# A change to a kernel

A Trainium2 kernel in raw Bass. Each change is traced through the code before it is run; then its result is given, and at the end why.

## The inputs

From the reference program:

~~~python
kernel_name = 'mk_flamingo_gated_d2_seqx_r8_593f73'
~~~

The reference program's inputs, by name, type and shape:

~~~text
x: float32 [16, 128, 128]
ctx_1024: float32 [16, 77, 128]
fside_BxS2_0: float32 [16, 77]
g_xattn: float32 [2]
g_ffn: float32 [2]
L0_xattn_W_out: float32 [128, 128]
L0_xattn_b_out: float32 [128]
L0_ffn_expert_sel: float32 [16, 128]
L0_ffn_keys: float32 [16, 128, 32]
L0_ffn_values: float32 [16, 32, 128]
L0_ffn_route_scale: float32 [1]
L1_xattn_Wq: float32 [128, 1024]
L1_xattn_Wk: float32 [128, 1024]
L1_xattn_Wv: float32 [128, 1024]
L1_xattn_Wo: float32 [1024, 128]
L1_ffn_Wg: float32 [8, 128]
L1_ffn_W1: float32 [8, 128, 512]
L1_ffn_b1: float32 [8, 512]
L1_ffn_W2: float32 [8, 512, 128]
L1_ffn_b2: float32 [8, 128]
~~~

## The kernel

This version passes the check below. Parts that the changes do not touch are left out, as marked.

~~~python
from collections import namedtuple
from contextlib import ExitStack
import numpy as np
import concourse.bass as bass
from concourse import mybir
ALU = mybir.AluOpType
ACT = mybir.ActivationFunctionType
AX = mybir.AxisListType
F32 = mybir.dt.float32
F32R = mybir.dt.float32r
BF16 = mybir.dt.bfloat16
U32 = mybir.dt.uint32
P = 128
EPS = 1e-5
BIG = float(1 << 20)
def gated_layers_kernel(nc, t, out):
    NB, NQ, D = t["x"].shape[1], t["x"].shape[0], t["x"].shape[2]
    NK = t["ind"].shape[0]
    NH = t["wqT"].shape[0] * t["wqT"].shape[1] // 64
    HD = 64
    NE0 = t["selT"].shape[1]
    H0 = t["keys"].shape[1]
    ES = H0 // NE0
    TOPK0 = 4
    NE = t["wgT"].shape[1]
    HID = t["w1"].shape[2]
    MC = HID // P
    T = NB * NQ
    CAP = int(round(2 * T * 1.05 / NE))
    ST = -(-CAP // P)
    TAIL = CAP - (ST - 1) * P
    HALF = CAP // 2
    RW = D + 4
    HCUT = [0, 5, 10, 16]
    GB = 4
    GN = GB * NK
    assert NQ == D == P and NH == 16 and CAP % 2 == 0
    ctx = ExitStack()
    with ctx:
        def sb(name, shape, dt=F32):
            return ctx.enter_context(nc.sbuf_tensor(name, shape, dt))
        def sem(name):
            return ctx.enter_context(nc.semaphore(name))
        x_sb = sb("x_sb", [P, NB, D])
        res = sb("res", [P, NB, D])
        G = sb("G", [P, NB, NH * NK])
        ctxT = sb("ctxT", [P, NB * NK])
        ctx_split = sb("ctx_split", [P, 2, NB * NK], F32R)
        wv_hi = sb("wv_hi", [P, NH * HD], F32R)
        wv_lo = sb("wv_lo", [P, NH * HD], F32R)
        m_hi = sb("m_hi", [P, NH * P], F32R)
        m_lo = sb("m_lo", [P, NH * P], F32R)
        stage = sb("stage", [P, 4, NH * HD])
# ... lines 54 to 56 left out
        vals = sb("vals", [P, H0 // P, D])
        wo = sb("wo", [P, NH * HD // P, D])
# ... lines 59 to 62 left out
        gates = sb("gates", [P, 5])
        tg = sb("tg", [P, 4])
        valg = sb("valg", [P, 1])
        ident = sb("ident", [P, P])
        ones_bf = sb("ones_bf", [P, P], BF16)
        before = sb("before", [P, P], BF16)
# ... lines 69 to 130 left out
        cut = [0]
        def over_g(n):
            a = cut[0]
            cut[0] += n
            assert cut[0] <= NB * NH * NK
            return g_flat[:, a:a + n]
# ... lines 137 to 142 left out
        YS = ((0, 2), (2, ST - 1), (ST - 1, ST))
# ... lines 144 to 147 left out
        banks = [ctx.enter_context(nc.psum_tensor(f"bank{n}", [P, 512], F32)) for n in range(8)]
        B0, B1, B2, B3, B4, B5, B6, B7 = banks
        slots_dram = nc.dram_tensor("slots", [NE * CAP, RW], F32, kind="Internal").ap()
        names = """ld_m ld_ctx ld_gates ld_wv ld_x ld_w ld_b2 consts tanh_ready xb_ready m_mm m_hi_ready m_lo_ready
        ctx_split wv_hi_ready wv_split g_mm g_act g_dve scaled
        st0 st1 st2 st3 mv0 mv1 mv2 mv3 ve0 ve1 ve2 ve3 rs0 rs1 rs2 rs3 xn0 xn1 xn2 xn3
        xn0_t xn1_t xn2_t xn3_t xnT0 xnT1 xnT2 xnT3
        ctA_ready s0_mm nm0_ready p0_ready v0_mm v0_ready ri0_ready p0_t p0T_ready o0_mm x1_ready
# ... lines 156 to 164 left out
        S = namedtuple("Semaphores", names)(*[sem(n) for n in names])
        block = ctx.enter_context(nc.Block())
        LAG = 5
        Batches = namedtuple("Batches", "i l n0 n1 n2 n3 n4")
        def at(eng, s, n):
            if not isinstance(n, int) or n > 0:
                eng.wait_ge(s, n)
        def own_wait(eng):
            eng.wait_ge(S.consts, 1)
        def pipeline(eng, step):
            def batches(i):
                if not isinstance(i, int):
                    return Batches(i, *[i - k for k in range(LAG + 1)])
                return Batches(i, *[i - k if 0 <= i - k < NB else None for k in range(LAG + 1)])
            for i in range(LAG + 1):
                step(batches(i))
            with eng.Fori(LAG + 2, NB + 1) as i:
                step(batches(i - 1))
            for i in range(NB, NB + LAG):
                step(batches(i))
        def bank_read(pe, n, *readings):
            for s, per, nth, place, ago in readings:
                b = n.i - 1 - place - ago
                if not isinstance(b, int) or 0 <= b < NB:
                    pe.wait_ge(s, per * b + nth)
                    return
        def cols(n, w):
            return bass.ds(n * w, w) if not isinstance(n, int) else slice(n * w, n * w + w)
        def one(n):
            return bass.ds(n, 1) if not isinstance(n, int) else slice(n, n + 1)
        def row_of(tensor, n):
            return tensor[:, one(n), :].rearrange("p o d -> p (o d)")
        @block.sync
        def _(sp):
            sp.dma_start(stage[:, 0, :], t["wqT"].rearrange("p m d -> p (m d)")).then_inc(S.ld_m, 16)
            sp.dma_start(stage[:, 1, :], t["wkT"].rearrange("p m d -> p (m d)")).then_inc(S.ld_m, 16)
            sp.dma_start(ctxT[:, :], t["ctxT"]).then_inc(S.ld_ctx, 16)
            sp.dma_start(x_sb[:, :, :], t["x"]).then_inc(S.ld_x, 16)
            for g, at_g in ((t["g_xattn"], 0), (t["g_ffn"], 2), (t["rscale"], 4)):
                n = g.shape[1]
                sp.dma_start(gates[:, at_g:at_g + n], g.broadcast_to([P, n])).then_inc(S.ld_gates, 16)
            sp.dma_start(bout[:, :], t["bout"].broadcast_to([P, D])).then_inc(S.ld_gates, 16)
            sp.dma_start(stage[:, 2, :], t["wv"]).then_inc(S.ld_wv, 16)
# ... lines 208 to 219 left out
            def step(n):
                if n.n0 is not None:
                    at(sp, S.s0_mm, n.n0)
                    at(sp, S.v0_mm, n.n0)
                    sp.dma_start(ctA[:, :], t["ctxT"][:, cols(n.n0, NK)]).then_inc(S.ctA_ready, 16)
                if n.n2 is not None:
                    at(sp, S.v1_mm, 2 * n.n2)
                    sp.dma_start(ctD[:, :, :].bitcast(F32), ctx_split[:, :, cols(n.n2, NK)].bitcast(F32)).then_inc(S.ctD_ready, 16)
                if n.n4 is not None:
                    sp.wait_ge(S.x3_ready, n.n4 + 1)
                    sp.dma_start(out[cols(n.n4, P), :], row_of(res, n.n4)).then_inc(S.out_rows, 16)
            sp.wait_ge(S.ctx_split, 2)
            pipeline(sp, step)
            def load(e, n):
                at(sp, S.xeT_mm, e - 1)
                at(sp, S.tok_conv, e - 1)
                if isinstance(e, int):
                    lo = slice(e * CAP, e * CAP + (ST - 1) * P)
                    hi = slice(e * CAP + (ST - 1) * P, (e + 1) * CAP)
                else:
                    lo = bass.ds(e * CAP, (ST - 1) * P)
                    hi = bass.ds(e * CAP + (ST - 1) * P, TAIL)
                sp.dma_start(xe[n][:, 0:ST - 1, :],
                             slots_dram[lo, :].rearrange("(s p) c -> p s c", p=P)).then_inc((S.xe_load0, S.xe_load1)[n], 16)
                sp.dma_start(xe[n][0:TAIL, ST - 1, :], slots_dram[hi, :]).then_inc((S.xe_load0, S.xe_load1)[n], 16)
            def weights(e, n):
                at(sp, S.y_mm, 3 * (e - 1))
                sp.dma_start(w1_sb[n], t["w1"][one(e), :, :].rearrange("o p h -> p (o h)")).then_inc((S.w_load0, S.w_load1)[n], 16)
                sp.dma_start(w2_sb[n], t["w2"][one(e), :, :, :].rearrange("o p m d -> p (o m) d")).then_inc((S.w_load0, S.w_load1)[n], 16)
# ... lines 249 to 265 left out
        def _(pool):
# ... lines 267 to 283 left out
            pool.affine_select(out=before[:, :], in_=ones_bf[:, :], compare_op=ALU.is_gt, fill=0.0, base=0,
                               pattern=[[1, P]], channel_multiplier=-1).then_inc(S.consts, 1)
            pool.wait_ge(S.tanh_ready, 1)
            pool.tensor_scalar(bout[:, :], bout[:, :], tg[:, 0:1], None, ALU.mult).then_inc(S.xb_ready, 1)
            pool.wait_ge(S.xb_ready, 1)
            pool.wait_ge(S.ld_x, 16)
            pool.tensor_tensor(res[:, :, :], x_sb[:, :, :], bout[:, None, :].broadcast_to([P, NB, D]),
                               ALU.add).then_inc(S.xb_ready, 1)
            pool.wait_ge(S.mv0, 1)
            pool.tensor_tensor(ve0[:, :], mv0[:, :, 1], eps[:, :].broadcast_to([P, NB]), ALU.add).then_inc(S.ve0, 1)
            pool.wait_ge(S.ve0, 1)
            pool.tensor_tensor(rs0[:, :], ve0[:, :], mhalf[:, :].broadcast_to([P, NB]), ALU.pow).then_inc(S.rs0, 1)
            pool.tensor_tensor(valg[:, :], tg[:, 2:3], gates[:, 4:5], ALU.mult).then_inc(S.scaled, 1)
            pool.wait_ge(S.scaled, 1)
            pool.wait_ge(S.ld_w, 16 * 8)
            pool.tensor_scalar(vals[:, :, :], vals[:, :, :], valg[:, :], None, ALU.mult).then_inc(S.scaled, 1)
            pool.wait_ge(S.ld_wv, 16)
            pool.tensor_copy(wv_hi[:, :], stage[:, 2, :]).then_inc(S.wv_hi_ready, 1)
            pool.wait_ge(S.wv_hi_ready, 1)
            pool.tensor_tensor(wv_lo[:, :], stage[:, 2, :], wv_hi[:, :].bitcast(F32), ALU.subtract).then_inc(S.wv_split, 1)
            pool.tensor_scalar(wo[:, :, :], wo[:, :, :], tg[:, 1:2], None, ALU.mult).then_inc(S.scaled, 1)
            def rstd(k, n):
                at(pool, [S.xn0, S.xn1, S.xn2, S.xn3][k], n)
                pool.wait_ge([S.ve0, S.ve1, S.ve2, S.ve3][k], n + 1)
                pool.tensor_tensor(rs[k][:, :], ve[k][:, :], mhalf[:, :], ALU.pow).then_inc([S.rs0, S.rs1, S.rs2, S.rs3][k], 1)
            def var_eps(k, n):
                pool.wait_ge([S.mv0, S.mv1, S.mv2, S.mv3][k], n + 1)
                pool.tensor_tensor(ve[k][:, :], mv[k][:, 1:2], eps[:, :], ALU.add).then_inc([S.ve0, S.ve1, S.ve2, S.ve3][k], 1)
            def step(n):
                if n.n2 is not None:
                    at(pool, S.v1_ready, 2 * n.n2)
                    pool.tensor_copy(indD[:, :], ind[:, one(n.n2)]).then_inc(S.indD_ready, 1)
                if n.n1 is not None:
                    var_eps(2, n.n1)
                if n.n4 is not None:
                    at(pool, S.sc0_done, 16 * n.n4)
                    at(pool, S.sc1_done, 16 * n.n4)
                    pool.tensor_copy(rows[:, :, D:D + 1], token[:, one(n.n4)][:, None, :].broadcast_to([P, 2, 1])).then_inc(S.tok_ready, 1)
                if n.n1 is not None:
                    rstd(2, n.n1)
                if n.n2 is not None:
                    pool.wait_ge(S.ri1_ready, n.n2 + 1)
                    at(pool, S.p1_t, 4 * n.n2)
                    pool.tensor_tensor(p1n[:, :, :], p1[:, :, :], ri1[:, :, None].broadcast_to([P, NH, NK]),
                                       ALU.mult).then_inc(S.p1n_ready, 1)
                if n.n0 is not None:
                    var_eps(1, n.n0)
                    rstd(1, n.n0)
                if n.n4 is not None:
                    k = 1 + n.n4
                    pool.wait_ge(S.pos_ready, k)
                    pool.wait_ge(S.carry_ready, k)
                    at(pool, S.sidx_ready, n.n4)
                    pool.tensor_tensor(slot[:, :, :], pos[:, :, :], sgn[:, :, :], ALU.mult).then_inc(S.slot_a, 1)
                    pool.wait_ge(S.slot_a, k + 1)
                    pool.tensor_tensor(pos[:, 1, :], pos[:, 1, :], carry[:, 0, :], ALU.add).then_inc(S.slot_c, 1)
                    pool.tensor_tensor(slot[:, :, :], slot[:, :, :], slot0[:, :, :], ALU.add).then_inc(S.slot_b, 1)
                    own_wait(pool)
                    pool.wait_ge(S.slot_c, k)
                    pool.tensor_scalar(over[:, :, :], pos[:, :, :], float(CAP), BIG, ALU.is_ge, ALU.mult).then_inc(S.slot_d, 1)
                    pool.wait_ge(S.slot_b, k)
                    pool.wait_ge(S.slot_d, k)
                    pool.tensor_tensor(slot[:, :, :], slot[:, :, :], over[:, :, :], ALU.add).then_inc(S.slot_e, 1)
                    pool.wait_ge(S.slot_e, k)
                    pool.tensor_tensor(slot[:, :, :], slot[:, :, :], oh[:, :, :], ALU.mult).then_inc(S.slot_f, 1)
                    own_wait(pool)
                    pool.wait_ge(S.sidx_ready, k)
                    pool.wait_ge(S.cw_ready, k)
                    pool.wait_ge(S.tok_ready, k)
                    if isinstance(n.n4, int) and n.n4 == 0:
                        pool.wait_ge(S.init_rows, 32 * NE)
                    for c, done in ((0, S.sc0_done), (1, S.sc1_done)):
                        pool.indirect_dma_start(slots_dram, bass.IndirectOffsetOnAxis(ap=sidx[:, c:c + 1], axis=0),
                                                rows[:, c, :], None, bounds_check=NE * CAP - 1,
                                                oob_is_err=False).then_inc(done, 16)
                if n.n3 is not None:
                    var_eps(3, n.n3)
                    rstd(3, n.n3)
# ... lines 362 to 364 left out
            def bias(e, n):
                at(pool, S.h_ready, 2 * MC * (e - 1))
                pool.tensor_copy(b1e[n][:, :], b1[:, cols(e, MC)]).then_inc(S.b1_ready, 1)
# ... lines 368 to 392 left out
        def _(pe):
# ... lines 394 to 401 left out
            pe.wait_ge(S.m_lo_ready, 8)
            pe.wait_ge(S.ctx_split, 2)
            def g_group(g):
                for h in range(NH):
                    k = NH // 2 * g + h // 2
                    at(pe, S.g_act if h % 2 == 0 else S.g_dve, k - 3)
                    c = cols(g, GN)
                    w = slice(P * h, P * h + P)
                    dst = banks[h % 8][:, 0:GN]
                    pe.matmul(dst, m_hi[:, w], ctx_split[:, 0, c], start=True, stop=False)
                    pe.matmul(dst, m_hi[:, w], ctx_split[:, 1, c], start=False, stop=False)
                    pe.matmul(dst, m_lo[:, w], ctx_split[:, 0, c], start=False, stop=True).then_inc(S.g_mm, 1)
            g_group(0)
            with pe.Fori(1, NB // GB) as g:
                g_group(g)
            pe.wait_ge(S.g_act, NB // GB * NH // 2)
            pe.wait_ge(S.g_dve, NB // GB * NH // 2)
            pe.wait_ge(S.scaled, 3)
            pe.wait_ge(S.wv_split, 1)
            pe.wait_ge(S.consts, 1)
            pe.wait_ge(S.ld_w, 16 * 8)
            def context(bank, heads):
                for h in heads:
                    mm = pe.matmul(bank[HD * (h % 2):HD * (h % 2) + HD, P * (h // 2 % 4):P * (h // 2 % 4) + P],
                                   v1[:, HD * h:HD * h + HD], p1T[:, P * h:P * h + P], start=True, stop=True)
                return mm
            def values(j, bank):
                c = slice(512 * j, 512 * j + 512)
                pe.matmul(bank[0:NK, :], ctD[:, 0, :], wv_hi[:, c], start=True, stop=False)
                pe.matmul(bank[0:NK, :], ctD[:, 0, :], wv_lo[:, c], start=False, stop=False)
                pe.matmul(bank[0:NK, :], ctD[:, 1, :], wv_hi[:, c], start=False, stop=True).then_inc(S.v1_mm, 1)
            def scores(j, n, bank):
                a, b = HCUT[j] * NK, HCUT[j + 1] * NK
                pe.matmul(bank[:, 0:b - a], xnT[2][:, :], row_of(G, n)[:, a:b], start=True, stop=True).then_inc(S.s1_mm, 1)
            def probs_t(j, bank):
                for h in range(4 * j, 4 * j + 4):
                    mm = pe.transpose(bank[0:NK, P * (h % 4):P * (h % 4) + P], p1n[:, h, :], ident[:, :])
                mm.then_inc(S.p1_t, 1)
            def step(n):
                if n.n0 is not None:
                    pe.wait_ge(S.xn0, n.n0 + 1)
                    at(pe, S.hw_ready, n.n0)
                    pe.transpose(B1[:, 0:P], xn[0][:, :], ident[:, :]).then_inc(S.xn0_t, 1)
                if n.n3 is not None:
                    pe.wait_ge(S.v1_ready, 2 * n.n3 + 2)
                    pe.wait_ge(S.p1T_act, 2 * n.n3 + 2)
                    context(B5, range(8, 12))
                if n.n0 is not None:
                    pe.wait_ge(S.ctA_ready, 16 * n.n0 + 16)
                    at(pe, S.x2_ready, n.n0)
                    pe.matmul(B0[0:NK, 0:D], ctA[:, :], woutT[:, :], start=True, stop=True).then_inc(S.v0_mm, 1)
                    pe.wait_ge(S.xnT0, n.n0 + 1)
                    pe.matmul(B1[:, 0:NK], xnT[0][:, :], ctA[:, :], start=True, stop=True).then_inc(S.s0_mm, 1)
                if n.n2 is not None:
                    pe.wait_ge(S.ctD_ready, 16 * n.n2 + 16)
                    bank_read(pe, n, (S.x3_ready, 1, 1, 3, 1), (S.p1_exp, 3, 1, 1, 1), (S.v1_ready, 2, 1, 2, 1))
                    values(0, B2)
# ... lines 459 to 462 left out
                if n.n0 is not None:
                    pe.wait_ge(S.v0_ready, n.n0 + 1)
                    pe.wait_ge(S.p0_ready, n.n0 + 1)
                    pe.transpose(B0[0:NK, 0:P], p0[:, :], ident[:, :]).then_inc(S.p0_t, 1)
                if n.n3 is not None:
                    pe.wait_ge(S.p1T_dve, 2 * n.n3 + 2)
                    context(B5, range(12, 16)).then_inc(S.pv_mm, 1)
                if n.n4 is not None:
                    pe.wait_ge(S.xnT3, n.n4 + 1)
                    pe.matmul(B3[:, 0:NE], xnT[3][:, :], wgT[:, :], start=True, stop=True).then_inc(S.rg_mm, 1)
                if n.n0 is not None:
                    pe.wait_ge(S.p0T_ready, n.n0 + 1)
                    pe.matmul(B0[:, 0:D], p0T[:, :], v0[:, :], start=True, stop=True).then_inc(S.o0_mm, 1)
                if n.n1 is not None:
                    pe.wait_ge(S.xn2, n.n1 + 1)
                    bank_read(pe, n, (S.p0_ready, 1, 1, 0, 0), (S.hw_ready, 1, 1, 0, 1), (S.carry_ready, 1, 1, 4, 1),
                              (S.xnT2, 1, 1, 1, 1))
# ... lines 480 to 483 left out
                if n.n1 is not None:
                    pe.wait_ge(S.xnT2, n.n1 + 1)
                    bank_read(pe, n, (S.v1_ready, 2, 1, 2, 0), (S.x3_ready, 1, 1, 3, 1), (S.p1_exp, 3, 1, 1, 1))
                    scores(0, n.n1, B2)
# ... lines 488 to 493 left out
                if n.n4 is not None:
# ... lines 495 to 498 left out
                    pe.matmul(B1[:, 0:2 * NE], before[:, :], ohf, start=True, stop=True)
                    pe.matmul(B1[:, 2 * NE:4 * NE], ones_bf[:, :], ohf, start=True, stop=True).then_inc(S.pos_mm, 1)
                if n.n0 is not None:
                    pe.wait_ge(S.xn1, n.n0 + 1)
                    pe.transpose(B0[:, 0:P], xn[1][:, :], ident[:, :]).then_inc(S.xn1_t, 1)
                if n.n2 is not None:
                    bank_read(pe, n, (S.p1T_dve, 2, 2, 2, 1))
                    probs_t(1, B6)
                if n.n0 is not None:
                    pe.wait_ge(S.xnT1, n.n0 + 1)
                    pe.matmul(B0[:, 0:NE0], xnT[1][:, :], selT[:, :], start=True, stop=True).then_inc(S.r0_mm, 1)
                    bank_read(pe, n, (S.carry_ready, 1, 1, 4, 0), (S.xnT2, 1, 1, 1, 0), (S.p0_ready, 1, 1, 0, 0))
                    pe.matmul(B1[:, :], xnT[1][:, :], keys[:, :], start=True, stop=True).then_inc(S.h0_mm, 1)
                if n.n1 is not None:
                    bank_read(pe, n, (S.v1_ready, 2, 2, 2, 0), (S.p1_exp, 3, 3, 1, 1))
                    scores(2, n.n1, B4)
                if n.n2 is not None:
# ... lines 516 to 522 left out
                if n.n3 is not None:
                    pe.wait_ge(S.cT_act, n.n3 + 1)
                    bank_read(pe, n, (S.p1_exp, 3, 1, 1, 0), (S.v1_ready, 2, 1, 2, 0), (S.x3_ready, 1, 1, 3, 1))
                    for m in range(4):
# ... lines 527 to 529 left out
                    for m in range(H0 // P):
                        mm = pe.transpose(B0[:, P * m:P * m + P], hw[:, P * m:P * m + P], ident[:, :])
                    mm.then_inc(S.hw_t, 1)
                if n.n3 is not None:
                    pe.wait_ge(S.cT_dve, n.n3 + 1)
                    for m in range(4, 8):
                        mm = pe.matmul(B2[:, 0:D], cT[:, m, :], wo[:, m, :], start=False, stop=m == 7)
                    mm.then_inc(S.o1_mm, 1)
                if n.n0 is not None:
                    pe.wait_ge(S.hwT_ready, n.n0 + 1)
                    for m in range(H0 // P):
                        mm = pe.matmul(B0[:, 0:D], hwT[:, P * m:P * m + P], vals[:, m, :], start=m == 0, stop=m == H0 // P - 1)
                    mm.then_inc(S.y0_mm, 1)
                if n.n2 is not None:
                    pe.wait_ge(S.p1T_act, 2 * n.n2 + 1)
                    context(B3, range(0, 4)).then_inc(S.pv_mm, 1)
            pipeline(pe, step)
            def columns(e, n):
                pe.wait_ge((S.xe_load0, S.xe_load1)[n], 16 * (e - n) + 32)
                at(pe, S.xeT_act, e)
                at(pe, S.xeT_dve, e)
                at(pe, S.yb_ready, 3 * (e - 1))
                for s in range(ST):
                    k = P if s < ST - 1 else TAIL
                    mm = pe.transpose(banks[s // 4][:, P * (s % 4):P * (s % 4) + k], xe[n][0:k, s, 0:D], ident[0:k, 0:k])
                mm.then_inc(S.xeT_mm, 1)
            def hidden(e, n):
                pe.wait_ge((S.w_load0, S.w_load1)[n], 16 * (e - n) + 32)
                pe.wait_ge(S.xeT_act, e + 1)
                pe.wait_ge(S.xeT_dve, e + 1)
                for m in range(MC):
                    for j in range(2):
                        k = 2 * m + j
                        at(pe, S.h_ready, 2 * MC * e + k - 3)
                        pe.matmul(banks[2 + k % 4][:, 0:HALF], w1_sb[n][:, P * m:P * m + P],
                                  xeT[n][:, HALF * j:HALF * j + HALF], start=True, stop=True).then_inc(S.h_mm, 1)
# ... lines 566 to 578 left out
            def expert(e, n):
                columns(e + 1, 1 - n)
                y_rows(e, n)
                hidden(e + 1, 1 - n)
# ... lines 583 to 590 left out
        def _(act):
            for q in range(4):
                act.wait_ge(S.m_mm, q + 1)
                for o in range(2):
                    dst = m_hi[:, :].rearrange("p (h d) -> p h d", d=P)[:, 4 * q + o:4 * q + o + 3:2, :]
                    act.copy(dst, banks[q + 4 * o][:, 0:2 * P].rearrange("p (h d) -> p h d", d=P)).then_inc(S.m_hi_ready, 1)
            act.wait_ge(S.ld_gates, 16 * 4)
            act.activation(tg[:, :], gates[:, 0:4], ACT.Tanh, bias=0.0).then_inc(S.tanh_ready, 1)
            def g_group(g):
                for h in range(0, NH, 2):
                    act.wait_ge(S.g_mm, NH * g + h + 1)
                    dst = G[:, cols(g, GB), NK * h:NK * h + NK]
                    act.copy(dst, banks[h % 8][:, 0:GN].rearrange("p (b k) -> p b k", k=NK)).then_inc(S.g_act, 1)
            g_group(0)
            with act.Fori(1, NB // GB) as g:
                g_group(g)
            def step(n):
                if n.n0 is not None:
                    act.wait_ge(S.xn0_t, n.n0 + 1)
                    at(act, S.s0_mm, n.n0)
                    act.mul(xnT[0][:, :], B1[:, 0:P], float(D) ** -0.5).then_inc(S.xnT0, 1)
                if n.n3 is not None:
                    act.wait_ge(S.pv_mm, 2 * n.n3 + 1)
                    at(act, S.o1_mm, n.n3)
                    act.copy(cT[:, 0:4, :], B3[:, :].rearrange("p (m q) -> p m q", q=NQ)).then_inc(S.cT_act, 1)
                if n.n0 is not None:
                    act.wait_ge(S.v0_mm, n.n0 + 1)
                    at(act, S.o0_mm, n.n0)
                    act.activation(v0[:, :], B0[0:NK, 0:D], ACT.Copy, scale=tg[0:NK, 0:1]).then_inc(S.v0_ready, 1)
                    act.wait_ge(S.nm0_ready, n.n0 + 1)
                    at(act, S.p0_t, n.n0)
                    at(act, S.ri0_ready, n.n0)
                    act.activation(p0[:, :], B1[:, 0:NK], ACT.Exp, bias=nm0[:, :], accum_out=sum0[:, :]).then_inc(S.p0_ready, 1)
                if n.n4 is not None:
                    act.wait_ge(S.xn3_t, n.n4 + 1)
                    act.copy(xnT[3][:, :], B3[:, 0:P]).then_inc(S.xnT3, 1)
                if n.n0 is not None:
                    act.wait_ge(S.p0_t, n.n0 + 1)
                    act.copy(p0T[:, :], B0[0:NK, 0:P]).then_inc(S.p0T_ready, 1)
                if n.n2 is not None:
                    act.wait_ge(S.v1_mm, 2 * n.n2 + 1)
                    act.wait_ge(S.indD_ready, n.n2 + 1)
                    at(act, S.pv_mm, 2 * n.n2 - 1 if not isinstance(n.n2, int) or n.n2 > 0 else 0)
                    act.activation(v1[:, 0:512], B2[0:NK, :], ACT.Copy, scale=indD[:, :]).then_inc(S.v1_ready, 1)
                if n.n1 is not None:
                    act.wait_ge(S.xn2_t, n.n1 + 1)
                    at(act, S.s1_mm, 3 * n.n1)
                    act.mul(xnT[2][:, :], B1[:, 0:P], float(HD) ** -0.5).then_inc(S.xnT2, 1)
# ... lines 639 to 643 left out
                if n.n2 is not None:
                    act.wait_ge(S.v1_mm, 2 * n.n2 + 2)
                    at(act, S.pv_mm, 2 * n.n2)
                    act.activation(v1[:, 512:1024], B4[0:NK, :], ACT.Copy, scale=indD[:, :]).then_inc(S.v1_ready, 1)
                if n.n0 is not None:
                    act.wait_ge(S.xn1_t, n.n0 + 1)
                    at(act, S.h0_mm, n.n0)
                    act.copy(xnT[1][:, :], B0[:, 0:P]).then_inc(S.xnT1, 1)
                    act.wait_ge(S.r0_mm, n.n0 + 1)
                    at(act, S.er1_ready, n.n0)
                    act.activation(er[:, :], B0[:, 0:NE0], ACT.Exp, bias=0.0, scale=-1.0).then_inc(S.er_ready, 1)
                def softmax_exp(j, bank):
                    act.wait_ge(S.nm1_ready, 3 * n.n1 + 1 + j)
                    if j == 0:
                        at(act, S.p1n_ready, n.n1)
                    for h in range(HCUT[j], HCUT[j + 1]):
                        c = NK * (h - HCUT[j])
                        last = act.activation(p1[:, h, :], bank[:, c:c + NK], ACT.Exp, bias=nm1[:, h:h + 1],
                                              accum_out=sum1[:, h:h + 1])
                    last.then_inc(S.p1_exp, 1)
# ... lines 664 to 666 left out
                if n.n2 is not None:
                    act.wait_ge(S.p1_t, 4 * n.n2 + 1)
                    at(act, S.pv_mm, 2 * n.n2 - 1 if not isinstance(n.n2, int) or n.n2 > 0 else 0)
                    act.copy(p1T[:, 0:512], B5[0:NK, :]).then_inc(S.p1T_act, 1)
                    act.wait_ge(S.p1_t, 4 * n.n2 + 3)
                    at(act, S.pv_mm, 2 * n.n2)
                    act.copy(p1T[:, 1024:1536], B7[0:NK, :]).then_inc(S.p1T_act, 1)
                if n.n0 is not None:
                    act.wait_ge(S.hw_t, n.n0 + 1)
                    at(act, S.y0_mm, n.n0)
                    act.copy(hwT[:, :], B0[:, :]).then_inc(S.hwT_ready, 1)
                if n.n1 is not None:
                    softmax_exp(2, B4)
            pipeline(act, step)
            act.activation(eps_gelu[:, :], eps[:, :], ACT.Gelu, bias=0.0)
            def expert(e, n):
                act.wait_ge(S.xeT_mm, e + 1)
                act.copy(xeT[n][:, 0:512], banks[0][:, :]).then_inc(S.xeT_act, 1)
                for m in range(MC):
                    for j in range(2):
                        k = 2 * m + j
                        act.wait_ge(S.h_mm, 2 * MC * e + k + 1)
                        at(act, S.y_mm, 3 * (e - 1))
                        act.wait_ge(S.b1_ready, e + 1)
                        act.activation(hT[n][:, m, HALF * j:HALF * j + HALF], banks[2 + k % 4][:, 0:HALF], ACT.Gelu,
                                       bias=b1e[n][:, m:m + 1]).then_inc(S.h_ready, 1)
# ... lines 693 to 698 left out
        def _(dve):
# ... lines 700 to 711 left out
            def g_group(g, with_stats=False):
                for h in range(1, NH, 2):
                    if with_stats:
                        for b in (h - 1, h):
                            own_wait(dve)
                            dve.wait_ge(S.ld_x, 16)
                            dve.bn_stats(st0[:, b, :], x_sb[:, b, :]).then_inc(S.st0, 1)
                    dve.wait_ge(S.g_mm, NH * g + h + 1)
                    dst = G[:, cols(g, GB), NK * h:NK * h + NK]
                    dve.tensor_copy(dst, banks[h % 8][:, 0:GN].rearrange("p (b k) -> p b k", k=NK)).then_inc(S.g_dve, 1)
            g_group(0, True)
            for b in range(NB):
                own_wait(dve)
                dve.wait_ge(S.st0, b + 1)
                last = dve.bn_aggr(mv0[:, b, :], st0[:, b, :])
            last.then_inc(S.mv0, 1)
            with dve.Fori(1, NB // GB) as g:
                g_group(g)
            dve.wait_ge(S.xb_ready, 2)
            dve.wait_ge(S.rs0, 1)
            def stats(k, n, ready):
                own_wait(dve)
                dve.wait_ge(ready, n + 1)
                dve.bn_stats(st[k][:, :], row_of(res, n)).then_inc([S.st0, S.st1, S.st2, S.st3][k], 1)
            def mean_var(k, n):
                own_wait(dve)
                dve.wait_ge([S.st0, S.st1, S.st2, S.st3][k], n + 1)
                at(dve, [S.ve0, S.ve1, S.ve2, S.ve3][k], n)
                dve.bn_aggr(mv[k][:, :], st[k][:, :]).then_inc([S.mv0, S.mv1, S.mv2, S.mv3][k], 1)
            def normed(k, n, dst, reader):
                dve.wait_ge([S.rs0, S.rs1, S.rs2, S.rs3][k], n + 1)
                at(dve, reader, n)
                dve.tensor_scalar(dst, row_of(res, n), mv[k][:, 0:1], rs[k][:, :], ALU.subtract,
                                  ALU.mult).then_inc([S.xn0, S.xn1, S.xn2, S.xn3][k], 1)
            def row_max(j, n, bank):
                nh = HCUT[j + 1] - HCUT[j]
                dve.wait_ge(S.s1_mm, 3 * n + 1 + j)
                at(dve, S.p1_exp, 3 * n - 2 + j if not isinstance(n, int) or n > 0 else 0)
                dve.tensor_reduce(nm1[:, HCUT[j]:HCUT[j + 1]], bank[:, 0:nh * NK].rearrange("p (h k) -> p h k", k=NK), AX.X,
                                  ALU.max, negate=True).then_inc(S.nm1_ready, 1)
            def step(n):
                if n.n2 is not None:
                    dve.wait_ge(S.p1_exp, 3 * n.n2 + 3)
                    at(dve, S.p1n_ready, n.n2)
                    dve.reciprocal(ri1[:, :], sum1[:, :]).then_inc(S.ri1_ready, 1)
                if n.n4 is not None:
# ... lines 758 to 761 left out
                    x3 = res[:, one(n.n4), :].broadcast_to([P, 2, D])
                    dve.tensor_scalar(rows[:, :, 0:D], x3, mv[3][:, 0:1], rs[3][:, :], ALU.subtract, ALU.mult).then_inc(S.xn3, 1)
                if n.n0 is not None:
                    dve.wait_ge(S.s0_mm, n.n0 + 1)
# ... lines 766 to 835 left out
                if n.n0 is not None:
# ... lines 837 to 859 left out
                    dve.scalar_tensor_tensor(out=hw[:, :].rearrange("p (e s) -> p e s", s=ES),
                                             in0=B1[:, :].rearrange("p (e s) -> p e s", s=ES), scalar=0.0,
                                             in1=w0[:, :, None].broadcast_to([P, NE0, ES]), op0=ALU.max,
                                             op1=ALU.mult).then_inc(S.hw_ready, 1)
                if n.n1 is not None:
                    row_max(2, n.n1, B4)
                if n.n2 is not None:
                    dve.wait_ge(S.p1_t, 4 * n.n2 + 4)
                    at(dve, S.pv_mm, 2 * n.n2)
                    dve.tensor_copy(p1T[:, 1536:2048], B6[0:NK, :]).then_inc(S.p1T_dve, 1)
                if n.n3 is not None:
                    dve.wait_ge(S.o1_mm, n.n3 + 1)
                    dve.tensor_tensor(row_of(res, n.n3), B2[:, 0:D], row_of(res, n.n3), ALU.add).then_inc(S.x3_ready, 1)
                    stats(3, n.n3, S.x3_ready)
                    mean_var(3, n.n3)
                if n.n0 is not None:
                    dve.wait_ge(S.y0_mm, n.n0 + 1)
                    dve.tensor_tensor(row_of(res, n.n0), B0[:, 0:D], row_of(res, n.n0), ALU.add).then_inc(S.x2_ready, 1)
                    stats(2, n.n0, S.x2_ready)
                    mean_var(2, n.n0)
            pipeline(dve, step)
            dve.wait_ge(S.ld_b2, 16)
            def slots_in(e, n):
                dve.wait_ge(S.xeT_mm, e + 1)
                dve.tensor_copy(xeT[n][:, 512:CAP], banks[1][:, 0:TAIL]).then_inc(S.xeT_dve, 1)
                at(dve, S.add_done, 16 * ST * (e - 1))
                dve.tensor_copy(tok_u[n][:, 0:ST - 1], xe[n][:, 0:ST - 1, D])
                dve.tensor_copy(tok_u[n][0:TAIL, ST - 1:ST], xe[n][0:TAIL, ST - 1, D:D + 1])
                dve.tensor_copy(gate_e[n][:, 0:ST - 1, :], xe[n][:, 0:ST - 1, D + 1:D + 2])
                dve.tensor_copy(gate_e[n][0:TAIL, ST - 1, :], xe[n][0:TAIL, ST - 1, D + 1:D + 2]).then_inc(S.tok_conv, 1)
            def rows_out(e, n):
                for j, (a, b) in enumerate(YS):
                    k = P if j < 2 else TAIL
                    yj = ye[n][0:k, a:b, :]
                    dve.wait_ge(S.y_mm, 3 * e + 1 + j)
                    dve.tensor_tensor(yj, (banks[6], banks[7], banks[1])[j][0:k, 0:D * (b - a)].rearrange("p (s d) -> p s d", d=D),
                                      b2[0:k, one(e), :].broadcast_to([k, b - a, D]), ALU.add).then_inc(S.yb_ready, 1)
                    if j > 0:
                        dve.wait_ge(S.tok_conv, e + 1)
                        dve.wait_ge(S.yb_ready, 3 * e + 1 + j)
                        dve.tensor_tensor(yj, yj, gate_e[n][0:k, a:b, :].broadcast_to([k, b - a, D]),
                                          ALU.mult).then_inc((S.yw1_ready, S.yw2_ready)[j - 1], 1)
# ... lines 902 to 910 left out
def kernel(x, ctx_1024, fside_BxS2_0, g_xattn, g_ffn, L0_xattn_W_out, L0_xattn_b_out, L0_ffn_expert_sel, L0_ffn_keys,
# ... lines 912 to 916 left out
    NB, NQ, D = x.shape
    E, _, H = L1_ffn_W1.shape
# ... lines 919 to 943 left out
    for name, a in lay.items():
        arrays[f"in_{name}"] = np.ascontiguousarray(a)
        t[name] = nc.dram_tensor(f"in_{name}", a.shape, mybir.dt.from_np(a.dtype), kind="ExternalInput").ap()
    pad = -(-int(round(2 * NB * NQ * 1.05 / E)) // P) * P
    out = nc.dram_tensor("out", (NB * NQ + pad, D), F32, kind="ExternalOutput").ap()
# ... lines 949 to 952 left out
~~~

## The check

Each version is built for the chip and then run in the instruction-level simulator with its race detector on. The run must end, and the outputs must be finite and agree with the reference within bounds. A version can fail by a data race, a semaphore race, a deadlock, NaN or inf, wrong values, a read of memory that it has not written, or a refusal by the build. The simulator fills memory that was never written with NaN and refuses most reads of bytes that still belong to an earlier tile. The race detector takes semaphore waits and drains, with what follows from them, as order. Queue order serves between TensorE's matmuls and transposes, except in the row-tile case below; on another engine it does not order a compute instruction's write after an earlier compute instruction's read, whatever the distance. It also counts as data races, when nothing orders them, two engines on one PSUM bank and 32-partition quadrant, reads included; two matmuls from different row tiles of one tiling mode into one bank and quadrant; and two Pool instructions in which different Q7 cores both read or both write the same 16 partitions, the cores being counted from each operand's start partition. A wait on an engine's compute instruction covers its earlier compute instructions. Most reads of SBUF or PSUM bytes last written under another tensor's name are refused, padding included.

## Change 1, to the kernel above

~~~diff
--- before.py
+++ after.py
@@ -34,6 +34,9 @@
     HCUT = [0, 5, 10, 16]
     GB = 4
     GN = GB * NK
+    G_FIRST = 2
+    G_FILL = {1: (2, 1, 6, 1, 5, 1, 0), 2: (2, 1, 6, 1, 5, 1, 0)}
+    assert sum(map(sum, G_FILL.values())) == (NB // GB - G_FIRST) * NH
     assert NQ == D == P and NH == 16 and CAP % 2 == 0
     ctx = ExitStack()
     with ctx:
@@ -149,7 +152,7 @@
         B0, B1, B2, B3, B4, B5, B6, B7 = banks
         slots_dram = nc.dram_tensor("slots", [NE * CAP, RW], F32, kind="Internal").ap()
         names = """ld_m ld_ctx ld_gates ld_wv ld_x ld_w ld_b2 consts tanh_ready xb_ready m_mm m_hi_ready m_lo_ready
-        ctx_split wv_hi_ready wv_split g_mm g_act g_dve scaled
+        ctx_split wv_hi_ready wv_split g_mm g_act g_dve gf_mm gf_act scaled
         st0 st1 st2 st3 mv0 mv1 mv2 mv3 ve0 ve1 ve2 ve3 rs0 rs1 rs2 rs3 xn0 xn1 xn2 xn3
         xn0_t xn1_t xn2_t xn3_t xnT0 xnT1 xnT2 xnT3
         ctA_ready s0_mm nm0_ready p0_ready v0_mm v0_ready ri0_ready p0_t p0T_ready o0_mm x1_ready
@@ -188,6 +191,12 @@
                 if not isinstance(b, int) or 0 <= b < NB:
                     pe.wait_ge(s, per * b + nth)
                     return
+        def g_products(n, place):
+            counts = [G_FILL[i][p] for i in G_FILL for p in range(len(G_FILL[i]))]
+            if n.l is None or not isinstance(n.i, int) or n.i not in G_FILL:
+                return range(0)
+            k = len(G_FILL[1]) * (n.i - 1) + place
+            return range(sum(counts[:k]), sum(counts[:k + 1]))
         def cols(n, w):
             return bass.ds(n * w, w) if not isinstance(n, int) else slice(n * w, n * w + w)
         def one(n):
@@ -412,10 +421,10 @@
                     pe.matmul(dst, m_hi[:, w], ctx_split[:, 1, c], start=False, stop=False)
                     pe.matmul(dst, m_lo[:, w], ctx_split[:, 0, c], start=False, stop=True).then_inc(S.g_mm, 1)
             g_group(0)
-            with pe.Fori(1, NB // GB) as g:
+            for g in range(1, G_FIRST):
                 g_group(g)
-            pe.wait_ge(S.g_act, NB // GB * NH // 2)
-            pe.wait_ge(S.g_dve, NB // GB * NH // 2)
+            pe.wait_ge(S.g_act, G_FIRST * NH // 2)
+            pe.wait_ge(S.g_dve, G_FIRST * NH // 2)
             pe.wait_ge(S.scaled, 3)
             pe.wait_ge(S.wv_split, 1)
             pe.wait_ge(S.consts, 1)
@@ -437,7 +446,19 @@
                 for h in range(4 * j, 4 * j + 4):
                     mm = pe.transpose(bank[0:NK, P * (h % 4):P * (h % 4) + P], p1n[:, h, :], ident[:, :])
                 mm.then_inc(S.p1_t, 1)
+            def g_fill(n, place):
+                for q in g_products(n, place):
+                    g, hh = G_FIRST + q // NH, q % NH
+                    at(pe, S.gf_act, q - 2)
+                    c = cols(g, GN)
+                    w = slice(P * hh, P * hh + P)
+                    dst = banks[5 + q % 3][:, 0:GN]
+                    pe.matmul(dst, m_hi[:, w], ctx_split[:, 0, c], start=True, stop=False)
+                    pe.matmul(dst, m_hi[:, w], ctx_split[:, 1, c], start=False, stop=False)
+                    pe.matmul(dst, m_lo[:, w], ctx_split[:, 0, c], start=False, stop=True).then_inc(S.gf_mm, 1)
             def step(n):
+                if isinstance(n.i, int) and n.i == 3:
+                    pe.wait_ge(S.gf_act, (NB // GB - G_FIRST) * NH)
                 if n.n0 is not None:
                     pe.wait_ge(S.xn0, n.n0 + 1)
                     at(pe, S.hw_ready, n.n0)
@@ -452,6 +473,7 @@
                     pe.matmul(B0[0:NK, 0:D], ctA[:, :], woutT[:, :], start=True, stop=True).then_inc(S.v0_mm, 1)
                     pe.wait_ge(S.xnT0, n.n0 + 1)
                     pe.matmul(B1[:, 0:NK], xnT[0][:, :], ctA[:, :], start=True, stop=True).then_inc(S.s0_mm, 1)
+                g_fill(n, 0)
                 if n.n2 is not None:
                     pe.wait_ge(S.ctD_ready, 16 * n.n2 + 16)
                     bank_read(pe, n, (S.x3_ready, 1, 1, 3, 1), (S.p1_exp, 3, 1, 1, 1), (S.v1_ready, 2, 1, 2, 1))
@@ -464,6 +486,7 @@
                     pe.wait_ge(S.v0_ready, n.n0 + 1)
                     pe.wait_ge(S.p0_ready, n.n0 + 1)
                     pe.transpose(B0[0:NK, 0:P], p0[:, :], ident[:, :]).then_inc(S.p0_t, 1)
+                g_fill(n, 1)
                 if n.n3 is not None:
                     pe.wait_ge(S.p1T_dve, 2 * n.n3 + 2)
                     context(B5, range(12, 16)).then_inc(S.pv_mm, 1)
@@ -473,6 +496,7 @@
                 if n.n0 is not None:
                     pe.wait_ge(S.p0T_ready, n.n0 + 1)
                     pe.matmul(B0[:, 0:D], p0T[:, :], v0[:, :], start=True, stop=True).then_inc(S.o0_mm, 1)
+                g_fill(n, 2)
                 if n.n1 is not None:
                     pe.wait_ge(S.xn2, n.n1 + 1)
                     bank_read(pe, n, (S.p0_ready, 1, 1, 0, 0), (S.hw_ready, 1, 1, 0, 1), (S.carry_ready, 1, 1, 4, 1),
@@ -501,6 +525,7 @@
                 if n.n0 is not None:
                     pe.wait_ge(S.xn1, n.n0 + 1)
                     pe.transpose(B0[:, 0:P], xn[1][:, :], ident[:, :]).then_inc(S.xn1_t, 1)
+                g_fill(n, 3)
                 if n.n2 is not None:
                     bank_read(pe, n, (S.p1T_dve, 2, 2, 2, 1))
                     probs_t(1, B6)
@@ -509,6 +534,7 @@
                     pe.matmul(B0[:, 0:NE0], xnT[1][:, :], selT[:, :], start=True, stop=True).then_inc(S.r0_mm, 1)
                     bank_read(pe, n, (S.carry_ready, 1, 1, 4, 0), (S.xnT2, 1, 1, 1, 0), (S.p0_ready, 1, 1, 0, 0))
                     pe.matmul(B1[:, :], xnT[1][:, :], keys[:, :], start=True, stop=True).then_inc(S.h0_mm, 1)
+                g_fill(n, 4)
                 if n.n1 is not None:
                     bank_read(pe, n, (S.v1_ready, 2, 2, 2, 0), (S.p1_exp, 3, 3, 1, 1))
                     scores(2, n.n1, B4)
@@ -530,6 +556,7 @@
                     for m in range(H0 // P):
                         mm = pe.transpose(B0[:, P * m:P * m + P], hw[:, P * m:P * m + P], ident[:, :])
                     mm.then_inc(S.hw_t, 1)
+                g_fill(n, 5)
                 if n.n3 is not None:
                     pe.wait_ge(S.cT_dve, n.n3 + 1)
                     for m in range(4, 8):
@@ -540,6 +567,7 @@
                     for m in range(H0 // P):
                         mm = pe.matmul(B0[:, 0:D], hwT[:, P * m:P * m + P], vals[:, m, :], start=m == 0, stop=m == H0 // P - 1)
                     mm.then_inc(S.y0_mm, 1)
+                g_fill(n, 6)
                 if n.n2 is not None:
                     pe.wait_ge(S.p1T_act, 2 * n.n2 + 1)
                     context(B3, range(0, 4)).then_inc(S.pv_mm, 1)
@@ -602,8 +630,14 @@
                     dst = G[:, cols(g, GB), NK * h:NK * h + NK]
                     act.copy(dst, banks[h % 8][:, 0:GN].rearrange("p (b k) -> p b k", k=NK)).then_inc(S.g_act, 1)
             g_group(0)
-            with act.Fori(1, NB // GB) as g:
+            for g in range(1, G_FIRST):
                 g_group(g)
+            def g_fill(n, place):
+                for q in g_products(n, place):
+                    g, hh = G_FIRST + q // NH, q % NH
+                    act.wait_ge(S.gf_mm, q + 1)
+                    act.copy(G[:, cols(g, GB), NK * hh:NK * hh + NK],
+                             banks[5 + q % 3][:, 0:GN].rearrange("p (b k) -> p b k", k=NK)).then_inc(S.gf_act, 1)
             def step(n):
                 if n.n0 is not None:
                     act.wait_ge(S.xn0_t, n.n0 + 1)
@@ -621,12 +655,14 @@
                     at(act, S.p0_t, n.n0)
                     at(act, S.ri0_ready, n.n0)
                     act.activation(p0[:, :], B1[:, 0:NK], ACT.Exp, bias=nm0[:, :], accum_out=sum0[:, :]).then_inc(S.p0_ready, 1)
+                g_fill(n, 0)
                 if n.n4 is not None:
                     act.wait_ge(S.xn3_t, n.n4 + 1)
                     act.copy(xnT[3][:, :], B3[:, 0:P]).then_inc(S.xnT3, 1)
                 if n.n0 is not None:
                     act.wait_ge(S.p0_t, n.n0 + 1)
                     act.copy(p0T[:, :], B0[0:NK, 0:P]).then_inc(S.p0T_ready, 1)
+                g_fill(n, 1)
                 if n.n2 is not None:
                     act.wait_ge(S.v1_mm, 2 * n.n2 + 1)
                     act.wait_ge(S.indD_ready, n.n2 + 1)
@@ -645,6 +681,7 @@
                     act.wait_ge(S.v1_mm, 2 * n.n2 + 2)
                     at(act, S.pv_mm, 2 * n.n2)
                     act.activation(v1[:, 512:1024], B4[0:NK, :], ACT.Copy, scale=indD[:, :]).then_inc(S.v1_ready, 1)
+                g_fill(n, 2)
                 if n.n0 is not None:
                     act.wait_ge(S.xn1_t, n.n0 + 1)
                     at(act, S.h0_mm, n.n0)
@@ -652,6 +689,7 @@
                     act.wait_ge(S.r0_mm, n.n0 + 1)
                     at(act, S.er1_ready, n.n0)
                     act.activation(er[:, :], B0[:, 0:NE0], ACT.Exp, bias=0.0, scale=-1.0).then_inc(S.er_ready, 1)
+                g_fill(n, 3)
                 def softmax_exp(j, bank):
                     act.wait_ge(S.nm1_ready, 3 * n.n1 + 1 + j)
                     if j == 0:
@@ -671,10 +709,13 @@
                     act.wait_ge(S.p1_t, 4 * n.n2 + 3)
                     at(act, S.pv_mm, 2 * n.n2)
                     act.copy(p1T[:, 1024:1536], B7[0:NK, :]).then_inc(S.p1T_act, 1)
+                g_fill(n, 4)
                 if n.n0 is not None:
                     act.wait_ge(S.hw_t, n.n0 + 1)
                     at(act, S.y0_mm, n.n0)
                     act.copy(hwT[:, :], B0[:, :]).then_inc(S.hwT_ready, 1)
+                g_fill(n, 5)
+                g_fill(n, 6)
                 if n.n1 is not None:
                     softmax_exp(2, B4)
             pipeline(act, step)
@@ -725,7 +766,7 @@
                 dve.wait_ge(S.st0, b + 1)
                 last = dve.bn_aggr(mv0[:, b, :], st0[:, b, :])
             last.then_inc(S.mv0, 1)
-            with dve.Fori(1, NB // GB) as g:
+            for g in range(1, G_FIRST):
                 g_group(g)
             dve.wait_ge(S.xb_ready, 2)
             dve.wait_ge(S.rs0, 1)
~~~

### Trace

**Step 1. The hunks in order.**
- Constants: `G_FIRST = 2`, `G_FILL` with seven counts for i=1 and for i=2, and an assert on their sum.
- Semaphores: `gf_mm` and `gf_act` are new.
- `g_products(n, place)`: turns an iteration and a place into a range of product numbers q.
- PE preamble: the `Fori` over groups becomes `range(1, G_FIRST)`, and the two final waits drop to `G_FIRST * NH // 2`.
- PE `g_fill`: three matmuls into banks 5, 6, 7 (`5 + q % 3`), waits on `gf_act`, increments `gf_mm`.
- PE `step`: a wait on `gf_act` at i=3 and seven fill places.
- ACT preamble: one more group only. ACT `g_fill` copies a bank into G and increments `gf_act`; seven places in `step`.
- DVE preamble: groups 0 and 1 only.

**Step 2. Sizes.** 2+1+6+1+5+1+0 = 16, twice is 32. The assert needs (NB//GB − 2)·16 = 32, so NB//GB = 4 and NB = 16. This agrees with the stats loop, whose pairs (h−1, h) for odd h cover b = 0..15. Product ranges for i=1 are: place 0: 0–1, place 1: 2, place 2: 3–8, place 3: 9, place 4: 10–14, place 5: 15, place 6: none. For i=2: 16–17, 18, 19–24, 25, 26–30, 31, none.

**Step 3. Iterations.** `Batches(i, *[i - k ...])` fills l=i, n0=i−1, n1=i−2, n2=i−3. The first six iterations are Python ints. At i=1 only n0=0 is live (besides l). At i=2, n0=1 and n1=0. At i=3, n2=0. This matches `b = n.i - 1 - place - ago`.

**Step 4. Preamble counts.** Groups 0 and 1 give eight `g_act` and eight `g_dve` each, 16 in all, and PE waits for 2·16//2 = 16. The waits can be met, and they free all eight banks before the pipeline. Does any left-out line still wait for a larger `g_mm`, `g_act` or `g_dve`? Those lines are not printed, so nothing is rested on them.

**Step 5. Is the data ready and is G complete before use?** `m_lo_ready` ≥ 8 and `ctx_split` ≥ 2 are waited for before `g_group(0)`, on the same PE queue as the fills. G rows 8–15 come from the fills. `scores` on batch 8 runs at i=10, after `pe.wait_ge(S.gf_act, 32)` at i=3. Rows 0–7 are covered by the two waits of step 4. This closes. The operands are legal: matmuls write fp32 to PSUM within one bank, and ACT reads PSUM and writes SBUF.

**Step 6. Do banks 5–7 conflict with others?** The printed `context(B5, ...)` and `probs_t(1, B6)` belong to n3 and n2, first live at i=4 and i=3, after the 32-wait. The left-out `scores(1, ...)` has an unprinted bank, so this is not settled for i=2. Between fills, `at(pe, S.gf_act, q - 2)` makes product q wait for copies 0..q−3, the last one being the previous reader of the same bank. Only three products can therefore be outstanding. That closes reuse of a bank, but makes the relative order of PE and ACT matter.

**Step 7. Iteration 1, PE against ACT.** PE: `xn0_t`, `v0_mm`, `s0_mm`, q 0–1, `p0_t`, q 2, `o0_mm`, q 3–8. ACT: xnT0, v0, p0, copies 0–1, p0T, copy 2, copies 3–8, then `xn1_t`. PE at q=8 needs `gf_act` 6. At i=1 n1 and n2 are None, so ACT goes straight to copies 3–5. PE then issues `xn1_t`, q 9, `r0_mm`, `h0_mm`, q 10–14. q=12 needs 10, which includes copy 9, placed after `er`, whose `r0_mm` was issued earlier. q=14 needs 12, reached by copies 10 and 11. `hw_t` precedes q=15, and ACT copies hwT before copy 15. Iteration 1 ends with `gf_act` at 16.

**Step 8. Iteration 2, places 0 and 1.** PE q=16 needs 14 and q=17 needs 15. ACT makes copies 16 and 17 after p0. q=18 needs 16; ACT makes copy 18 after p0T. `gf_act` reaches 19.

**Step 9. Iteration 2, place 2.** On PE, `g_fill(n, 2)` stands after `o0_mm` and before
`if n.n1 is not None: pe.wait_ge(S.xn2, n.n1 + 1)`, the block which goes on to feed B1 for xn2. On ACT, `g_fill(n, 2)` stands after
`act.wait_ge(S.xn2_t, n.n1 + 1)` and `act.mul(xnT[2][:, :], B1[:, 0:P], ...)`, and after the v1 copy. With n1=0, ACT needs `xn2_t` ≥ 1.

PE by hand: q=19 waits for 17, met. q=20 waits for 18, met. q=21 waits for 19, met by copy 18. q=22 waits for `gf_act` ≥ 20, which is copy 19, the first copy of ACT's place 2.

Could ACT reach copy 19? It stands first at the `xn2_t` wait. The increment comes with PE's transpose of xn2 into B1. Its line is left out, but the `S.xn2` wait and the `bank_read` for B1 that introduce it are printed after PE's fill, and at i=1 n1 was None, so no earlier increment exists. PE cannot pass q=22 to get there. Each engine's waits hold its own later instructions, and no other engine increments `gf_act`.

**Step 10. Was it only the size of the group?** Three products fit without copies 19 and later; this place asks for six. In iteration 1 the same six passed because the n1 block was absent. So the cycle first appears at i=2, q=22, whatever the timing.

**Step 11. Remaining places.** Place 3 on ACT follows `er`, whose `r0_mm` PE issues before place 4. Place 4 at i=2 would need copies that follow the left-out early exps of n1; their scores precede place 4 on PE, since `scores(2)` is the third. Place 5 follows hwT on ACT and `hw_t` on PE. These show no further cycle, but are reached only after q=22.

**Step 12. Weighing.** The unprinted bank of `scores(1)` leaves a possible conflict, but that instruction comes after q=22 on PE. The cycle between PE (`gf_act` ≥ 20) and ACT (`xn2_t` ≥ 1) is certain on every schedule and is met first. The forecast is a deadlock in iteration 2.

Verdict before the run: it deadlocks (chance of passing: 3 in 100).

### Result

The version deadlocked.

~~~text
DeadlockException: Deadlock detected!
simulate(): machine quiescent with 32 timeline(s) still parked — deadlock:
  core 0 I-1069: parked on SemWait { wait: SyncWait { sync_type: semaphore, id: 120, ant_name: Some("gf_act"), wait_mode: sem_ge_imm, wait_value: Some(20), wait_reg: None }, receive_overhead_ns: 29 }
  core 0 I-2275: parked on SemWait { wait: SyncWait { sync_type: semaphore, id: 144, ant_name: Some("xn2_t"), wait_mode: sem_ge_imm, wait_value: Some(1), wait_reg: None }, receive_overhead_ns: 8 }
[cut]
~~~

## Trying a fix

Step 9 found this fault: `gf_act` 20 is PE's wait for q=22, and `xn2_t` 1 is ACT's wait before copy 19. Later lines of the message are cut. ACT's place 2 has to precede the `xn2_t` wait, matching PE's order.

~~~diff
--- before.py
+++ after.py
@@ -669,4 +669,5 @@
                     at(act, S.pv_mm, 2 * n.n2 - 1 if not isinstance(n.n2, int) or n.n2 > 0 else 0)
                     act.activation(v1[:, 0:512], B2[0:NK, :], ACT.Copy, scale=indD[:, :]).then_inc(S.v1_ready, 1)
+                g_fill(n, 2)
                 if n.n1 is not None:
                     act.wait_ge(S.xn2_t, n.n1 + 1)
@@ -682,5 +683,4 @@
                     at(act, S.pv_mm, 2 * n.n2)
                     act.activation(v1[:, 512:1024], B4[0:NK, :], ACT.Copy, scale=indD[:, :]).then_inc(S.v1_ready, 1)
-                g_fill(n, 2)
                 if n.n0 is not None:
                     act.wait_ge(S.xn1_t, n.n0 + 1)
~~~

ACT can now make copies 19 to 24 from PE's place 2, which needs only earlier copies, and PE then reaches the xn2 transpose. Counts and banks stay the same. Place 4 needs copy 26 for q=29; the early exps before it likely rest on scores issued before place 4. The left-out bank of `scores(1, ...)` and possible storage reuse of `m_hi` or `m_lo` remain risks, but moderate ones. Chance of passing: 85 in 100.

The patched version passed the check.

The run confirms that ACT's place 2 ahead of the `xn2_t` wait ends the deadlock, and that no further fault shows in this check; the patched version was not run on a chip. The patch cures the fault and keeps all 32 fills. ACT's scaling into `xnT[2]` at i=2 now queues behind copies 19 to 24. Directly behind `g_fill(n, 1)` on ACT would serve as well, since n2 is None at i=1 and i=2.

## Why change 1 failed

The deciding rule comes from the code: each engine waits in its own program order, so a wait can be met only if the increment it needs does not stand behind a wait on that engine's own later work. ACT alone increments `gf_act`. Before the change, every product of G was made and copied ahead of `pipeline`, and no fill stood between the waits of `step`.

A chip would hang too: the Trainium skill's page on debugging hangs names an unsatisfiable set of semaphore waits as a cause.

The trace in hindsight. The forecast was right, and by the real cause; steps 9 and 10 decided it and hold.

Steps 4, 6, 9 and 11 touch left-out lines. The failing run settles step 9's: `xn2_t` had not reached 1. The patched version differs only in the place of ACT's `g_fill(n, 2)`, so its pass settles the others for the check. No left-out wait asks for a larger preamble count than is reached. The bank of `scores(1)` brings no reported conflict with the fills. Step 11's claim of no further cycle holds with the counts unchanged.

To carry over. When work is slotted into numbered places on two engines with a bounded number outstanding, write both engines' orders side by side for each iteration where a new block becomes live. Where the consumer waits for a signal that the producer gives only after a place, count the products issued up to the end of that place which the consumer does not take before that wait, those of earlier places included. Check that they do not exceed the bound.
